# A change to a kernel

A Trainium2 kernel in raw Bass. Each change is traced through the code before it is run; then its result is given, and at the end why.

## The inputs

From the reference program:

~~~python
kernel_name = 'mk_seq_postln_d1_jaxref_r8_70a1f8'
_drawn_inputs = setup_inputs
def setup_inputs(seed: int=0):
    np.random.seed(seed)
    _w = jnp.asarray
    def _L0_attn_setup():
        import jax, jax.numpy as jnp
        import numpy as np
        LN_EPS = 1e-05
        key = jax.random.key(seed)
        ks = jax.random.split(key, 5)
        B, S, E, H = (4, 128, 128, 16)
        sd = E ** (-0.5)
        return {'x': jax.random.normal(ks[0], (B, S, E), jnp.float32), 'Wq': jax.random.normal(ks[1], (E, E), jnp.float32) * sd, 'Wk': jax.random.normal(ks[2], (E, E), jnp.float32) * sd, 'Wv': jax.random.normal(ks[3], (E, E), jnp.float32) * sd, 'bias_table': jax.random.normal(ks[4], (2 * S - 1, H), jnp.float32) * 0.02, 'ln_gamma': jnp.ones((E,), jnp.float32), 'ln_beta': jnp.zeros((E,), jnp.float32)}
    _L0_attn_in = _L0_attn_setup()
    def _L0_ffn_setup():
        import jax, jax.numpy as jnp
        import numpy as np
        B, T, D, FF, E, TOP_K = (8, 256, 128, 512, 8, 2)
        key = jax.random.key(seed)
        kx, kr, k1, k2 = jax.random.split(key, 4)
        x = jax.random.normal(kx, (B, T, D), dtype=jnp.float32)
        Wr = jax.random.normal(kr, (E, D), dtype=jnp.float32) * 0.02
        W1 = jax.random.normal(k1, (E, D, FF), dtype=jnp.float32) * 0.02
        W2 = jax.random.normal(k2, (E, FF, D), dtype=jnp.float32) * 0.02
        return {'x': x, 'Wr': Wr, 'W1': W1, 'W2': W2}
    _L0_ffn_in = _L0_ffn_setup()
    _d = {'L0_attn_x': _L0_attn_in['x'], 'L0_attn_Wq': _L0_attn_in['Wq'], 'L0_attn_Wk': _L0_attn_in['Wk'], 'L0_attn_Wv': _L0_attn_in['Wv'], 'L0_attn_bias_table': _L0_attn_in['bias_table'], 'L0_attn_ln_gamma': _L0_attn_in['ln_gamma'], 'L0_attn_ln_beta': _L0_attn_in['ln_beta'], 'L0_ffn_Wr': _L0_ffn_in['Wr'], 'L0_ffn_W1': _L0_ffn_in['W1'], 'L0_ffn_W2': _L0_ffn_in['W2']}
    _x0 = _d['L0_attn_x']
    _d['L0_attn_x'] = jax.random.normal(jax.random.fold_in(jax.random.key(seed), 1), (2, 1024, 128), dtype=_x0.dtype)
    del _x0
    return _d
def setup_inputs(seed=0):
    import zlib
    import numpy as np
    out = dict(_drawn_inputs(seed))
    spreads = {'L0_attn_ln_gamma': (1.0, 0.2), 'L0_attn_ln_beta': (0.0, 0.1)}
    factors = {}
    for name, (base, spread) in spreads.items():
        noise = np.random.default_rng([zlib.crc32(name.encode()), seed]).standard_normal(out[name].shape)
        drawn = base * np.exp(spread * noise) if base else spread * noise
        out[name] = jnp.asarray(drawn.astype(out[name].dtype))
    for name, factor in factors.items():
        out[name] = (out[name] * factor).astype(out[name].dtype)
    return out
~~~

## The kernel

This version passes the check below. Parts that the changes do not touch are left out, as marked.

~~~python
from contextlib import ExitStack
import numpy as np
import concourse.bass as bass
from concourse import mybir
F32 = mybir.dt.float32
BF16 = mybir.dt.bfloat16
I32 = mybir.dt.int32
U32 = mybir.dt.uint32
ALU = mybir.AluOpType
ACT = mybir.ActivationFunctionType
AX_X = mybir.AxisListType.X
P = 128
B, S, E = 2, 1024, 128
H = 16
D = E // H
N = B * S
NT = N // P
TABLE = 255
SCALE = float(E) ** -0.5
LN_EPS = 1e-5
NE, FF = 8, 512
CHUNK = 2 * N // NE
FC = FF // P
Q_PARTS = [0, 0, 0, 1, 1, 2]
K_PARTS = [0, 1, 2, 0, 1, 0]
ROWS = D * len(Q_PARTS)
MROWS = 3
HROWS = 64
PAIRS = H // 2
HALF = 512
GH = 4
NG = H // GH
KC = S // P
UNITS = B * (S // HALF) * NG
GROUP = 3
TILES = [(c, hh) for c in range(KC) for hh in range(GH)]
GROUPS = [TILES[i:i + GROUP] for i in range(0, len(TILES), GROUP)]
GPU = len(GROUPS)
RING = 4
ITER_UNITS = NG
ITERS = UNITS // ITER_UNITS
GPI = GPU * ITER_UNITS
ST = HALF // P
VW = 32
ROWF = E + 1
UNIT_DMAS = 7
ROUTE_UNIT = 1
ZROWS = 4
V_ITER = 17
CONST_STEPS = 21
SAFE = 36.0
def build(nc, x_rows, x_t, w_qkv_t, bias_toeplitz, bias_last, gamma, beta, wr_t, w1, w2, out):
    ctx = ExitStack()
    with ctx:
        def sb(name, shape, dt=F32):
            return ctx.enter_context(nc.sbuf_tensor(name, shape, dt))
        def psum(name, shape, dt=F32):
            return ctx.enter_context(nc.psum_tensor(name, shape, dt))
        def sem(name):
            return ctx.enter_context(nc.semaphore(name))
        q_op = nc.dram_tensor("q_op", (B, PAIRS, 2, ROWS, S), BF16, kind="Internal").ap()
        k_op = nc.dram_tensor("k_op", (B, PAIRS, 2, ROWS, S), BF16, kind="Internal").ap()
        m_op = nc.dram_tensor("m_op", (B, PAIRS, 2, MROWS, S), BF16, kind="Internal").ap()
        by_rank = nc.dram_tensor("by_rank", (NE * N, ROWF), F32, kind="Internal").ap()
        by_slot = nc.dram_tensor("by_slot", (2 * N, E), F32, kind="Internal").ap()
# ... lines 66 to 69 left out
        bound_max = sb("bound_max", [1, 1])
        is_safe = sb("is_safe", [1, 1], I32)
        row_max = sb("row_max", [P, GH * KC])
        neg_max = sb("neg_max", [GH * KC, 2, P])
# ... lines 74 to 85 left out
        ident = sb("ident", [P, P])
        ones = sb("ones", [P, P])
        tri = sb("tri", [P, P], BF16)
        ones_bf = sb("ones_bf", [P, P], BF16)
        zero_rows = sb("zero_rows", [B * H * MROWS, S], BF16)
        zero_fill = sb("zero_fill", [P, ZROWS * ROWF])
        vsum = sb("vsum", [P, B, 3, E])
        ubase = sb("ubase", [P, B, 3, E])
        corr_t = sb("corr_t", [P, B * NG, 2 * P])
        bias_out = sb("bias_out", [P, NT, E])
        q_g = [sb(f"q_g{i}", [P, 2, HALF], BF16) for i in range(2)]
        k_g = [sb(f"k_g{i}", [P, 2, S], BF16) for i in range(2)]
        v_g = [sb(f"v_g{i}", [P, KC, GH * VW]) for i in range(2)]
        probs = sb("probs", [P, RING, GROUP, HALF])
        out_t = [sb(f"out_t{i}", [P, HALF]) for i in range(2)]
        rden = sb("rden", [P, ST, GH])
        attn = sb("attn", [P, ST, E])
        y_ln = sb("y_ln", [P, ST, E])
        stats = sb("stats", [P, NT, 6])
        mv = sb("mv", [P, NT, 2])
        rstd = sb("rstd", [P, NT])
        var_eps = sb("var_eps", [P, NT])
        expo = sb("expo", [P, NT])
        pay = [sb(f"pay{k}", [P, ST, ROWF]) for k in range(2)]
        ids = sb("ids", [P, 2, NT], I32)
        x1_all = sb("x1_all", [P, NT, E])
        x1_t = sb("x1_t", [P, HALF])
        logits = sb("logits", [P, ST, NE])
        top8 = sb("top8", [P, ST, 8])
        idx8 = sb("idx8", [P, ST, 8], U32)
        idx_f = sb("idx_f", [P, 2, ST])
        vals = sb("vals", [P, 2, NT])
        iota8 = sb("iota8", [P, ST, NE])
        onehot = sb("onehot", [P, 2, ST, NE])
        mask = sb("mask", [P, ST, NE], BF16)
        carry = sb("carry", [P, NE])
        carry_bf = sb("carry_bf", [P, NE], BF16)
        mask_sum = sb("mask_sum", [P, NE])
        picked = sb("picked", [P, 2, ST, NE])
        rank = sb("rank", [P, 2, ST])
        row_idx = sb("row_idx", [P, 2, ST], I32)
        counts = sb("counts", [P, NE])
        ends = sb("ends", [P, NE])
        skips = sb("skips", [P, NE])
        slot_f = sb("slot_f", [P, 4 * NE])
        slot_j = sb("slot_j", [P, 4 * NE])
        slot_add = sb("slot_add", [P, NE - 1, 4 * NE])
        slot_row = sb("slot_row", [P, 4 * NE], I32)
        w_pair = sb("w_pair", [P, 2, NT])
        e_gap = sb("e_gap", [P, NT])
        gap = sb("gap", [P, NT])
        gidx = [sb(f"gidx{i}", [P, 4], I32) for i in range(2)]
        sidx = [sb(f"sidx{i}", [P, 4], I32) for i in range(2)]
        xg = [sb(f"xg{i}", [P, 4, ROWF]) for i in range(2)]
        w1_g = [sb(f"w1_g{i}", [P, FF]) for i in range(2)]
        w2_g = [sb(f"w2_g{i}", [P, FC, E]) for i in range(2)]
        xg_t = [xt_sb[:, i * CHUNK:(i + 1) * CHUNK] for i in range(2)]
        y_g = [xt_sb[:, (2 + i) * CHUNK:(3 + i) * CHUNK].rearrange("p (t d) -> p t d", d=E) for i in range(2)]
        y_t = resid[:, 0, :]
        h_t = [probs[:, 2 * i:2 * i + 2].rearrange("p r g n -> p (r g n)")[:, 0:FC * CHUNK]
               .rearrange("p (f n) -> p f n", f=FC) for i in range(2)]
        slots = v_aug[:].rearrange("p c n -> p (c n)")[:, 0:NT * 2 * E].rearrange("p (t n) -> p t n", t=NT)
        scores = [psum(f"scores{i}", [P, GROUP, HALF]) for i in range(2)]
        bank = [psum(f"bank{i}", [P, HALF]) for i in range(2)]
        const_step = sem("const_step")
        wx_loaded = [sem(f"wx_loaded{i}") for i in range(5)]
        aux_loaded = [sem(f"aux_loaded{i}") for i in range(6)]
        m_zeroed = sem("m_zeroed")
        rank_zeroed = sem("rank_zeroed")
        proj_ready = sem("proj_ready")
        part1_ready = sem("part1_ready")
        parts_ready = sem("parts_ready")
        parts_stored = [sem(f"parts_stored{b}") for b in range(B)]
        bound_ready = sem("bound_ready")
        bound_turned = sem("bound_turned")
        safe_known = sem("safe_known")
        max_loaded = sem("max_loaded")
        max_scores = sem("max_scores")
        max_taken = sem("max_taken")
        max_turned = sem("max_turned")
        max_step = sem("max_step")
        max_split = sem("max_split")
        max_stored = sem("max_stored")
        v_ready = sem("v_ready")
        v_copied = sem("v_copied")
        vsum_ready = sem("vsum_ready")
        base_ready = sem("base_ready")
        corr_ready = sem("corr_ready")
        corr_copied = sem("corr_copied")
        corr_turned = sem("corr_turned")
        bias_ready = sem("bias_ready")
        xb_ready = sem("xb_ready")
        operands_loaded = [sem(f"operands_loaded{i}") for i in range(2)]
        scores_ready = sem("scores_ready")
        probs_ready = sem("probs_ready")
        unit_done = sem("unit_done")
        out_copied = sem("out_copied")
        out_turned = sem("out_turned")
        out_read = sem("out_read")
        v_step = sem("v_step")
        var_ready = sem("var_ready")
        rstd_ready = sem("rstd_ready")
        g_step = sem("g_step")
# ... lines 189 to 200 left out
        e_ready = sem("e_ready")
# ... lines 202 to 204 left out
        gathered = [sem(f"gathered{i}") for i in range(2)]
        xg_turned = sem("xg_turned")
        xg_copied = sem("xg_copied")
        hidden_ready = sem("hidden_ready")
# ... lines 209 to 211 left out
        y_ready = sem("y_ready")
        slots_sent = [sem(f"slots_sent{i}") for i in range(2)]
        slots_loaded = [sem(f"slots_loaded{i}") for i in range(4)]
        out_ready = sem("out_ready")
        out_stored = sem("out_stored")
        settled = sem("settled")
        SETUP_SLOTS = [scores[i // 3][:, i % 3, :] for i in range(6)] + [bank[0][:], bank[1][:]]
        def settle(engine):
            engine.sem_inc(settled, 1)
        block = ctx.enter_context(nc.Block())
        @block.sync
        def _(sp):
# ... lines 224 to 237 left out
            sp.wait_ge(v_copied, 4)
            sp.wait_ge(const_step, CONST_STEPS)
            sp.wait_ge(safe_known, 1)
            with sp.If(sp.value_load(is_safe[:]) == 0):
                with sp.Fori(0, B) as b:
                    for g in range(NG):
                        for a in range(2):
                            rows = slice(a * HROWS, a * HROWS + ROWS)
                            for op, to in ((k_op, k_g[0]), (q_op, k_g[1])):
                                sp.dma_start(to[rows, :, :],
                                             op[bass.ds(b, 1), 2 * g:2 * g + 2, a].rearrange("o p r s -> r (o p) s")
                                             ).then_inc(max_loaded, 16)
                        sp.wait_ge(max_split, sp.snap(b * NG + g + 1))
                        for j in range(MROWS):
                            sp.dma_start(m_op[bass.ds(b, 1), 2 * g:2 * g + 2, :, j, :]
                                         .rearrange("o p a (t s) -> (o p a) t s", s=P),
                                         max_part[:, j, :]).then_inc(max_stored, 16)
                        sp.wait_ge(max_stored, sp.snap(b * (NG * MROWS * 16) + (g + 1) * MROWS * 16))
                    settle(sp)
            with sp.Fori(0, B) as b:
                with sp.Fori(0, S // HALF) as half:
                    for g in range(NG):
                        i = g % 2
                        sp.wait_ge(unit_done, sp.snap(b * (NG * S // HALF) + half * NG + g + 1))
                        qs = bass.ds(half * HALF, HALF)
                        for a in range(2):
                            rows = slice(a * HROWS, a * HROWS + ROWS)
                            mrows = slice(a * HROWS + ROWS, a * HROWS + ROWS + MROWS)
                            sp.dma_start(k_g[i][rows, :, :],
                                         k_op[bass.ds(b, 1), 2 * g:2 * g + 2, a].rearrange("o p r s -> r (o p) s")
                                         ).then_inc(operands_loaded[i], 16)
                            sp.dma_start(q_g[i][rows, :, :],
                                         q_op[bass.ds(b, 1), 2 * g:2 * g + 2, a, :, qs].rearrange("o p r s -> r (o p) s")
                                         ).then_inc(operands_loaded[i], 16)
                            sp.dma_start(q_g[i][mrows, :, :],
                                         m_op[bass.ds(b, 1), 2 * g:2 * g + 2, a, :, qs].rearrange("o p r s -> r (o p) s")
                                         ).then_inc(operands_loaded[i], 16)
                        sp.dma_start(v_g[i][:], v_aug[:, bass.ds(b * KC, KC), g * GH * VW:(g + 1) * GH * VW]
                                     ).then_inc(operands_loaded[i], 16)
            with sp.Fori(0, NE // 2) as c2:
                for i in range(2):
                    sp.wait_ge(chunk_done, sp.snap(c2 * 2 + i + 1))
                    sp.dma_start(w1_g[i][:], w1[bass.ds(c2 * 2 + i, 1)].rearrange("o d f -> d (o f)")
                                 ).then_inc(w_loaded[i], 16)
                    sp.dma_start(w2_g[i][:], w2[bass.ds(c2 * 2 + i, 1)].rearrange("o (c f) d -> f (o c) d", f=P)
                                 ).then_inc(w_loaded[i], 16)
            for i in range(2):
                sp.wait_ge(slots_sent[i], 64 * (NE // 2))
            slot_rows = by_slot.rearrange("(t p k) d -> p t (k d)", p=P, k=2)
            for i in range(4):
# ... lines 288 to 296 left out
        def _(pool):
            steps = [0]
            def step(ins):
                steps[0] += 1
                ins.then_inc(const_step, 1)
            step(nc.gpsimd.memset(zero_rows[:], 0.0))
            pool.wait_ge(const_step, 1)
            pool.dma_start(m_op.rearrange("b p a r s -> (b p a r) s"), zero_rows[:]).then_inc(m_zeroed, 16)
            step(nc.gpsimd.memset(ones[:], 1.0))
            step(nc.gpsimd.memset(ident[:], 0.0))
            step(nc.gpsimd.memset(ones_bf[:], 1.0))
            step(nc.gpsimd.memset(tri[:], 0.0))
            pool.wait_ge(const_step, 5)
            step(nc.gpsimd.affine_select(out=ident[:], in_=ident[:], compare_op=ALU.not_equal, fill=1.0, base=0,
                                         pattern=[[-1, P]], channel_multiplier=1))
# ... lines 312 to 318 left out
            step(nc.gpsimd.memset(va[:, KC:, :, D:VW], 0.0))
            pool.wait_ge(const_step, 13)
            step(nc.gpsimd.memset(va[:, :, :, D:D + 1], 1.0))
            step(nc.gpsimd.memset(expo[:], -0.5))
            step(nc.gpsimd.iota(iota8[:], pattern=[[0, ST], [1, NE]], base=0, channel_multiplier=0,
                                allow_small_or_imprecise_dtypes=True))
            step(nc.gpsimd.iota(ids[:], pattern=[[1, 2], [2 * P, NT]], base=0, channel_multiplier=2))
            step(nc.gpsimd.iota(slot_j[:], pattern=[[P, 4 * NE]], base=0, channel_multiplier=1,
                                allow_small_or_imprecise_dtypes=True))
            step(nc.gpsimd.memset(carry[:], 0.0))
            step(nc.gpsimd.memset(carry_bf[:], 0.0))
            step(nc.gpsimd.memset(zero_fill[:], 0.0))
            assert steps[0] == CONST_STEPS
            pool.wait_ge(const_step, CONST_STEPS)
            fill = by_rank.rearrange("(p f r) d -> p f (r d)", p=P, r=ZROWS)
            n_fill = fill.shape[1]
            for i in range(4):
                pool.dma_start(fill[:, i * n_fill // 4:(i + 1) * n_fill // 4, :],
                               zero_fill[:].unsqueeze(1).broadcast_to([P, n_fill // 4, ZROWS * ROWF])
                               ).then_inc(rank_zeroed, 16)
            pool.wait_ge(aux_loaded[1], 16)
            pool.wait_ge(aux_loaded[3], 16)
            nc.gpsimd.tensor_tensor(xb[:], xb[:], beta_bc[:].unsqueeze(1).broadcast_to([P, NT, E]), ALU.add
                                    ).then_inc(xb_ready, 1)
            pool.sem_inc(pay_free, 1)
            g_steps = [0]
            def own(ins, base=0):
                g_steps[0] += 1
                ins.then_inc(g_step, 1)
                pool.wait_ge(g_step, base + g_steps[0])
                settle(pool)
            def inverse_roots(n, base):
                own(nc.gpsimd.tensor_scalar(var_eps[:, 0:n], mv[:, 0:n, 1], LN_EPS, None, ALU.add), base)
                nc.gpsimd.tensor_tensor(rstd[:, 0:n], var_eps[:, 0:n], expo[:, 0:n], ALU.pow).then_inc(rstd_ready, 1)
            G_ITER = 6
            with pool.Fori(0, ITERS) as it:
                base = pool.snap(it * G_ITER)
                for k in range(2):
                    pool.wait_ge(var_ready, pool.snap(it * 2 + k + 1))
                    settle(pool)
                    inverse_roots(ST, base)
                pool.wait_ge(x1_ready, pool.snap(it + 1))
                settle(pool)
                nc.gpsimd.tensor_copy(pay[1][:, :, 0:E], pay[0][:, :, 0:E])
                nc.gpsimd.tensor_copy(x1_all[:, bass.ds(it * ST, ST), :], pay[0][:, :, 0:E])
                for k in range(2):
                    own(nc.gpsimd.tensor_copy(pay[k][:, :, E:E + 1].bitcast(I32),
                                              ids[:, k, bass.ds(it * ST, ST)].unsqueeze(2)), base)
                pool.wait_ge(rank_zeroed, 64)
                pool.wait_ge(rows_ready, pool.snap(it + 1))
                settle(pool)
                for k in range(2):
                    for t in range(ST):
                        pool.indirect_dma_start(out=by_rank, in_=pay[k][:, t, :], in_offset=None,
                                                out_offset=bass.IndirectOffsetOnAxis(ap=row_idx[:, k, t:t + 1], axis=0)
                                                ).then_inc(rows_sent, 16)
                pool.wait_ge(rows_sent, pool.snap(it * (2 * ST * 16) + 2 * ST * 16))
                settle(pool)
                own(nc.gpsimd.memset(var_eps[:, ST:ST + 1], 0.0), base)
                own(nc.gpsimd.memset(var_eps[:, ST:ST + 1], 0.0), base)
                pool.sem_inc(pay_free, 1)
                assert g_steps[0] == G_ITER
            g_steps[0] = G_ITER * ITERS
            def gather(i, c, base):
                own(nc.gpsimd.tensor_copy(gidx[i][:], slot_row[:, bass.ds(c * 4, 4)]), base)
                for t in range(4):
                    pool.indirect_dma_start(out=xg[i][:, t, :], out_offset=None, in_=by_rank,
                                            in_offset=bass.IndirectOffsetOnAxis(ap=gidx[i][:, t:t + 1], axis=0)
                                            ).then_inc(gathered[i], 16)
            def scatter(i, c, base):
                pool.wait_ge(y_ready, c + 1)
                settle(pool)
                own(nc.gpsimd.tensor_copy(sidx[i][:].unsqueeze(2), xg[i][:, :, E:E + 1].bitcast(I32)), base)
                for t in range(4):
                    pool.indirect_dma_start(out=by_slot, in_=y_g[i][:, t, :], in_offset=None,
                                            out_offset=bass.IndirectOffsetOnAxis(ap=sidx[i][:, t:t + 1], axis=0)
                                            ).then_inc(slots_sent[i], 16)
            pool.wait_ge(slots_known, 1)
            for i in range(2):
                gather(i, i, 0)
            before = g_steps[0]
            with pool.Fori(0, NE // 2 - 1) as c2:
                base = pool.snap(c2 * 4)
                for i in range(2):
                    c = pool.snap(c2 * 2 + i)
                    scatter(i, c, base)
                    gather(i, pool.snap(c + 2), base)
                assert g_steps[0] == before + 4
            g_steps[0] = before + 4 * (NE // 2 - 1)
            for i in range(2):
                scatter(i, NE - 2 + i, 0)
            for i in range(4):
                pool.wait_ge(var_ready, 2 * ITERS + i + 1)
                sl = slice(ST * i, ST * (i + 1))
                own(nc.gpsimd.tensor_scalar(var_eps[:, sl], mv[:, sl, 1], LN_EPS, None, ALU.add))
                nc.gpsimd.tensor_tensor(rstd[:, sl], var_eps[:, sl], expo[:, sl], ALU.pow).then_inc(rstd_ready, 1)
        @block.scalar
        def _(act):
            act.dma_start(xb[:], x_rows.rearrange("(t p) d -> p t d", p=P)).then_inc(aux_loaded[1], 16)
            act.dma_start(gamma_bc[:], gamma.broadcast_to([P, E])).then_inc(aux_loaded[2], 16)
            act.dma_start(beta_bc[:], beta.broadcast_to([P, E])).then_inc(aux_loaded[3], 16)
            act.dma_start(last_bc[:], bias_last.broadcast_to([P, E])).then_inc(aux_loaded[4], 16)
            act.dma_start(wr_sb[:], wr_t).then_inc(aux_loaded[5], 16)
            for i in range(8):
                b, t, th = i // 4, i % 2, i // 2 % 2
                act.wait_ge(proj_ready, i + 1)
                nc.scalar.copy(part[0][:, t, b * S + th * HALF:b * S + (th + 1) * HALF], SETUP_SLOTS[i]
                               ).then_inc(part1_ready, 1)
            for i in range(4):
                act.wait_ge(v_ready, i + 1)
                nc.scalar.copy(v_aug[:, 4 * i:4 * i + 4, :].rearrange("p c (h w) -> p c h w", w=VW)[:, :, :, 0:D],
                               SETUP_SLOTS[i].rearrange("p (c h d) -> p c h d", c=4, d=D)).then_inc(v_copied, 1)
            with act.Fori(0, ITERS) as it:
                for n in range(GPI):
                    size = len(GROUPS[n % GPU])
                    act.wait_ge(scores_ready, act.snap(it * GPI + n + 1))
                    nc.scalar.activation(probs[:, n % RING, 0:size, :], scores[n % 2][:, 0:size, :], ACT.Exp,
                                         scale=SCALE).then_inc(probs_ready, 1)
            act.wait_ge(gap_ready, 1)
            nc.scalar.activation(e_gap[:], gap[:], ACT.Exp).then_inc(e_ready, 1)
            with act.Fori(0, NE // 2) as c2:
                for i in range(2):
                    for f in range(FC):
                        act.wait_ge(hidden_ready, act.snap(c2 * (2 * FC) + i * FC + f + 1))
                        nc.scalar.activation(h_t[i][:, f, :], SETUP_SLOTS[f], ACT.Gelu).then_inc(gelu_done, 1)
        @block.tensor
        def _(pe):
            pe.sem_inc(unit_done, 2)
            pe.sem_inc(chunk_done, 2)
            pe.wait_ge(wx_loaded[4], 16)
            for i in range(8):
                b, t, th = i // 4, i % 2, i // 2 % 2
                if t == 0:
                    pe.wait_ge(wx_loaded[2 * b + th], 16)
                tok = b * S + th * HALF
                nc.tensor.matmul(SETUP_SLOTS[i], wqkv_sb[:, t * E:(t + 1) * E], xt_sb[:, tok:tok + HALF],
                                 start=True, stop=True).then_inc(proj_ready, 1)
            pe.wait_ge(bound_ready, 1)
            pe.wait_ge(const_step, CONST_STEPS)
            nc.tensor.matmul(SETUP_SLOTS[4][0:1, 0:P], bound[:], ident[:], start=True, stop=True
                             ).then_inc(bound_turned, 1)
            for i in range(4):
                pe.wait_ge(parts_ready, i + 1)
                for c in range(4):
                    tok = (4 * i + c) * P
                    last = nc.tensor.matmul(SETUP_SLOTS[i][:, c * E:(c + 1) * E], xt_sb[:, tok:tok + P],
                                            wqkv_sb[:, 2 * E:3 * E], start=True, stop=True)
                last.then_inc(v_ready, 1)
            pe.wait_ge(const_step, CONST_STEPS)
            pe.wait_ge(safe_known, 1)
            for b in range(B):
                pe.wait_ge(vsum_ready, b + 1)
                last = nc.tensor.matmul(SETUP_SLOTS[4 + b][:, 0:3 * E], ones[:],
                                        vsum[:, b].rearrange("p k e -> p (k e)"), start=True, stop=True)
            last.then_inc(base_ready, 1)
            pe.wait_ge(aux_loaded[0], 16)
            pe.wait_ge(aux_loaded[5], 16)
            pe.wait_ge(v_copied, 4)
            for b in range(B):
                for g in range(NG):
                    n = b * NG + g
                    pe.wait_ge(parts_ready, 8) if n == 0 else None
                    if n >= 2:
                        pe.wait_ge(corr_copied, n - 1)
                    for hh in range(GH):
                        h = GH * g + hh
                        o = bank[n % 2][32 * hh:32 * hh + VW, :]
                        nc.tensor.matmul(o[:, 0:2 * P], v_aug[:, b * KC + KC - 1, h * VW:(h + 1) * VW], toep[:, h, :],
                                         start=True, stop=False)
                        last = nc.tensor.matmul(o[:, 0:P], v_aug[:, b * KC + KC - 2, h * VW:(h + 1) * VW],
                                                toep[:, h, P:2 * P], start=False, stop=True)
                    last.then_inc(corr_ready, 1)
            for b in range(B):
# ... lines 492 to 500 left out
            def score_group(n, i, k, u):
                if k == 0:
                    pe.wait_ge(operands_loaded[i], u)
                for j, (c, hh) in enumerate(GROUPS[k]):
                    pair, a = hh // 2, hh % 2
                    rows = slice(a * HROWS, (a + 1) * HROWS)
                    last = nc.tensor.matmul(scores[n % 2][:, j, :], k_g[i][rows, pair, c * P:(c + 1) * P],
                                            q_g[i][rows, pair, :], start=True, stop=True)
                last.then_inc(scores_ready, 1)
            def value_group(n, i, k):
                for j, (c, hh) in enumerate(GROUPS[k]):
                    last = nc.tensor.matmul(bank[i][32 * hh:32 * hh + VW, :], v_g[i][:, c, hh * VW:(hh + 1) * VW],
                                            probs[:, n % RING, j, :], start=(c == 0), stop=(c == KC - 1))
                if k == GPU - 1:
                    last.then_inc(unit_done, 1)
            def turn_outputs(u, it, wait):
                i = u % 2
                pe.wait_ge(out_copied, wait)
                for st in range(ST):
                    last = nc.tensor.transpose(bank[i][:, st * P:(st + 1) * P], out_t[i][:, st * P:(st + 1) * P],
                                               ident[:])
                last.then_inc(out_turned, 1)
            def turn_x1(it, units_read):
                pe.wait_ge(x1_ready, it + 1)
                pe.wait_ge(out_read, units_read + 1)
                for t in range(ST):
                    last = nc.tensor.transpose(bank[0][:, t * P:(t + 1) * P], pay[0][:, t, 0:E], ident[:])
                last.then_inc(x1_turned, 1)
            def route_logits(it):
                pe.wait_ge(x1_t_copied, it + 1)
                for t in range(ST):
                    last = nc.tensor.matmul(bank[0][:, t * NE:(t + 1) * NE], x1_t[:, t * P:(t + 1) * P], wr_sb[:],
                                            start=True, stop=True)
                last.then_inc(logits_ready, 1)
            def route_ranks(it):
                pe.wait_ge(mask_ready, it + 1)
                for t in range(ST):
                    o = bank[0][:, t * NE:(t + 1) * NE]
                    nc.tensor.matmul(o, ones_bf[:], carry_bf[:], start=True, stop=False)
                    for s in range(t):
                        nc.tensor.matmul(o, ones_bf[:], mask[:, s, :], start=False, stop=False)
                    last = nc.tensor.matmul(o, tri[:], mask[:, t, :], start=False, stop=True)
                last.then_inc(ranks_ready, 1)
            def unit(u, it, hooks=(), ahead=True):
                i = u % 2
                hooks = dict(hooks)
                for k in range(GPU):
                    n = u * GPU + k
                    pe.wait_ge(probs_ready, it * GPI + n + 1)
                    if k + 2 < GPU:
                        score_group(n + 2, i, k + 2, None)
                    elif ahead:
                        nu = u + 1
                        score_group(n + 2, nu % 2, k + 2 - GPU,
# ... lines 555 to 562 left out
                    if k in hooks:
                        hooks[k]()
            with pe.If(pe.value_load(is_safe[:]) == 0):
                with pe.Fori(0, B * NG) as n:
                    pe.wait_ge(max_loaded, pe.snap(n * 64 + 64))
                    for j in range(GH * KC):
# ... lines 569 to 571 left out
                        for c in range(2):
                            last = nc.tensor.matmul(scores[j % 2][:, c, :], k_g[1][rows, pair, st * P:(st + 1) * P],
                                                    k_g[0][rows, pair, c * HALF:(c + 1) * HALF], start=True, stop=True)
                        last.then_inc(max_scores, 1)
                    pe.wait_ge(max_taken, pe.snap(n * (GH * KC) + GH * KC + 2))
                    nc.tensor.transpose(bank[0][0:GH * KC, 0:P], row_max[:], ident[:]).then_inc(max_turned, 1)
            pe.wait_ge(operands_loaded[0], UNIT_DMAS * 16)
            for k in range(2):
                for_k = GROUPS[k]
                for j, (c, hh) in enumerate(for_k):
                    pair, a = hh // 2, hh % 2
                    rows = slice(a * HROWS, (a + 1) * HROWS)
                    last = nc.tensor.matmul(scores[k][:, j, :], k_g[0][rows, pair, c * P:(c + 1) * P],
                                            q_g[0][rows, pair, :], start=True, stop=True)
                last.then_inc(scores_ready, 1)
            unit(0, 0)
            unit(1, 0)
            with pe.Fori(0, ITERS - 1) as it_reg:
                it = pe.snap(it_reg)
                unit(2, it)
# ... lines 592 to 595 left out
            unit(2, ITERS - 1)
            unit(3, ITERS - 1, ahead=False)
            turn_outputs(3, ITERS - 1, UNITS)
            turn_x1(ITERS - 1, UNITS)
# ... lines 600 to 602 left out
            pe.wait_ge(rows_ready, ITERS)
            nc.tensor.matmul(bank[0][:, 0:NE], ones_bf[:], carry_bf[:], start=True, stop=True).then_inc(counts_ready, 1)
            def turn_rows(i, c, n):
                pe.wait_ge(gathered[i], n)
                for t in range(4):
                    last = nc.tensor.transpose(bank[i][:, t * P:(t + 1) * P], xg[i][:, t, 0:E], ident[:])
                last.then_inc(xg_turned, 1)
            def first_product(i, c, n):
                pe.wait_ge(w_loaded[i], n)
                pe.wait_ge(xg_copied, c + 1)
                for f in range(FC):
                    nc.tensor.matmul(SETUP_SLOTS[f], w1_g[i][:, f * P:(f + 1) * P], xg_t[i], start=True, stop=True
                                     ).then_inc(hidden_ready, 1)
            def second_product(i, c, n):
                pe.wait_ge(gelu_done, n)
                for f in range(FC):
                    last = nc.tensor.matmul(SETUP_SLOTS[4], w2_g[i][:, f, :], h_t[i][:, f, :],
                                            start=(f == 0), stop=(f == FC - 1))
                last.then_inc(chunk_done, 1)
            def turn_y(c):
                pe.wait_ge(y_copied, c + 1)
                for t in range(4):
                    last = nc.tensor.transpose(SETUP_SLOTS[5][:, t * P:(t + 1) * P], y_t[:, t * P:(t + 1) * P], ident[:])
                last.then_inc(y_turned, 1)
            def chunk(i, c, last=False):
                if not last:
                    n = 1 - i
                    turn_rows(n, c + 1, c * 32 + (64 + 32 * i))
                    second_product(i, c, c * FC + FC)
                    first_product(n, c + 1, c * 16 + (32 + 16 * i))
                else:
                    second_product(i, c, c * FC + FC)
                turn_y(c)
            pe.wait_ge(slots_known, 1)
            turn_rows(0, 0, 64)
            first_product(0, 0, 32)
            with pe.Fori(0, NE // 2 - 1) as c2:
                for i in range(2):
                    chunk(i, pe.snap(c2 * 2 + i))
            chunk(0, NE - 2)
            chunk(1, NE - 1, last=True)
        @block.vector
        def _(dve):
# ... lines 646 to 648 left out
            def own(ins, base=0):
                steps[0] += 1
                ins.then_inc(v_step, 1)
                dve.wait_ge(v_step, base + steps[0])
# ... lines 653 to 660 left out
            for i in range(8):
                b, t, th = i // 4, i % 2, i // 2 % 2
                tok = slice(b * S + th * HALF, b * S + (th + 1) * HALF)
                ins = nc.vector.tensor_reduce(part_max[:, t, 2 * b + th:2 * b + th + 1], part[0][:, t, tok], AX_X,
                                              ALU.max, apply_absolute_value=True)
            own(ins)
            own(nc.vector.tensor_reduce(qk_max[:], part_max[:], AX_X, ALU.max))
# ... lines 668 to 672 left out
            nc.vector.tensor_scalar(is_safe[:], bound_max[:], SAFE / (SCALE * 1.01), None, ALU.is_le
                                    ).then_inc(safe_known, 1)
            dve.wait_ge(const_step, CONST_STEPS)
            for b in range(B):
                dve.wait_ge(v_copied, 2 * (b + 1))
# ... lines 678 to 684 left out
            for b in range(B):
                own(nc.vector.tensor_tensor(ubase[:, b], SETUP_SLOTS[4 + b][:, 0:3 * E].rearrange("p (k e) -> p k e", k=3),
                                            last_bc[:].unsqueeze(1).broadcast_to([P, 3, E]), ALU.mult))
            for n in range(B * NG):
                dve.wait_ge(corr_ready, n + 1)
# ... lines 690 to 700 left out
            dve.wait_ge(safe_known, 1)
            with dve.If(dve.value_load(is_safe[:]) == 0):
                with dve.Fori(0, B * NG) as n:
                    for j in range(GH * KC):
                        dve.wait_ge(max_scores, dve.snap(n * (GH * KC) + j + 1))
# ... lines 706 to 720 left out
            def read_unit(u, it):
                i = u % 2
                dve.wait_ge(unit_done, it * ITER_UNITS + u + 3)
                nc.vector.tensor_copy(out_t[i][:], bank[i][:]).then_inc(out_copied, 1)
                dve.wait_ge(out_turned, it * ITER_UNITS + u + 1)
                turned = bank[i][:].rearrange("p (t h w) -> p t h w", t=ST, w=VW)
                own(nc.vector.reciprocal(rden[:], turned[:, :, :, D]), base[0])
                nc.vector.tensor_tensor(
                    attn[:, :, u * GH * D:(u + 1) * GH * D].rearrange("p t (h d) -> p t h d", d=D),
                    turned[:, :, :, 0:D], rden[:].unsqueeze(3).broadcast_to([P, ST, GH, D]), ALU.mult
                ).then_inc(out_read, 1)
            base = [0]
            def statistics(src, n, at=0):
                for t in range(n):
                    ins = nc.vector.bn_stats(stats[:, at + t, :], src(t))
                own(ins, base[0])
                settle(dve)
                for t in range(n):
                    ins = nc.vector.bn_aggr(mv[:, at + t, :], stats[:, at + t, :])
                ins.then_inc(var_ready, 1)
            def normalise(out_ap, src, n, at=0):
                for t in range(n):
                    ins = nc.vector.tensor_scalar(out_ap(t), src(t), mv[:, at + t, 0:1], rstd[:, at + t:at + t + 1],
                                                  ALU.subtract, ALU.mult)
                return ins
            def layer_norms(it):
                dve.wait_ge(out_read, it * ITER_UNITS + ITER_UNITS + 1)
                own(nc.vector.tensor_tensor(attn[:], attn[:], bias_out[:, bass.ds(it * ST, ST), :], ALU.add), base[0])
                statistics(lambda t: attn[:, t, :], ST)
                dve.wait_ge(rstd_ready, it * 2 + 1)
                own(normalise(lambda t: y_ln[:, t, :], lambda t: attn[:, t, :], ST), base[0])
                own(nc.vector.tensor_tensor(y_ln[:], y_ln[:], gamma_bc[:].unsqueeze(1).broadcast_to([P, ST, E]),
                                            ALU.mult), base[0])
                own(nc.vector.tensor_tensor(y_ln[:], y_ln[:], xb[:, bass.ds(it * ST, ST), :], ALU.add), base[0])
                statistics(lambda t: y_ln[:, t, :], ST)
                dve.wait_ge(rstd_ready, it * 2 + 2)
                dve.wait_ge(pay_free, it + 1)
                normalise(lambda t: pay[0][:, t, 0:E], lambda t: y_ln[:, t, :], ST).then_inc(x1_ready, 1)
            def route(it):
# ... lines 760 to 762 left out
                own(nc.vector.tensor_copy(logits[:], bank[0][:, 0:ST * NE].rearrange("p (t e) -> p t e", e=NE)), base[0])
                settle(dve)
                for t in range(ST):
                    ins = nc.vector.max(top8[:, t, :], logits[:, t, :])
                own(ins, base[0])
                settle(dve)
                for t in range(ST):
                    ins = nc.vector.max_index(idx8[:, t, :], top8[:, t, :], logits[:, t, :])
                own(ins, base[0])
                nc.vector.tensor_copy(vals[:, :, bass.ds(it * ST, ST)], top8[:, :, 0:2].rearrange("p t k -> p k t"))
                own(nc.vector.tensor_copy(idx_f[:], idx8[:, :, 0:2].rearrange("p t k -> p k t")), base[0])
                for k in range(2):
                    ins = nc.vector.tensor_tensor(onehot[:, k], iota8[:],
                                                  idx_f[:, k].unsqueeze(2).broadcast_to([P, ST, NE]), ALU.is_equal)
                own(ins, base[0])
                nc.vector.tensor_tensor(mask[:], onehot[:, 0], onehot[:, 1], ALU.add).then_inc(mask_ready, 1)
# ... lines 779 to 791 left out
            read_unit(0, 0)
            before = steps[0]
            with dve.Fori(0, ITERS - 1) as it_reg:
                it = dve.snap(it_reg)
                base[0] = dve.snap(it_reg * V_ITER)
# ... lines 797 to 801 left out
                route(it)
                assert steps[0] - before == V_ITER, steps[0] - before
            steps[0] = before + V_ITER * (ITERS - 1)
            base[0] = 0
            for u in range(1, 4):
# ... lines 807 to 817 left out
            own(nc.vector.tensor_reduce(slot_f[:], slot_add[:].rearrange("p e j -> p j e"), AX_X, ALU.add))
            nc.vector.tensor_tensor(slot_row[:], slot_f[:], slot_j[:], ALU.add).then_inc(slots_known, 1)
            nc.vector.tensor_tensor(gap[:], vals[:, 1], vals[:, 0], ALU.subtract).then_inc(gap_ready, 1)
            dve.wait_ge(e_ready, 1)
            own(nc.vector.tensor_scalar(gap[:], e_gap[:], 1.0, None, ALU.add))
            own(nc.vector.reciprocal(w_pair[:, 0], gap[:]))
            own(nc.vector.tensor_tensor(w_pair[:, 1], w_pair[:, 0], e_gap[:], ALU.mult))
            def copy_rows(i, c):
                dve.wait_ge(xg_turned, c + 1)
                nc.vector.tensor_copy(xg_t[i], bank[i][:]).then_inc(xg_copied, 1)
            def copy_y(i, c, first=False):
                dve.wait_ge(chunk_done, c + 3)
                nc.vector.tensor_copy(y_t, SETUP_SLOTS[4]).then_inc(y_copied, 1)
                dve.wait_ge(y_turned, c + 1)
                if not first:
                    dve.wait_ge(slots_sent[i], c * 32 - 32 * i)
                nc.vector.tensor_copy(y_g[i], SETUP_SLOTS[5].rearrange("p (t d) -> p t d", d=E)).then_inc(y_ready, 1)
            copy_rows(0, 0)
            for c in range(2):
                copy_rows(1 - c, c + 1)
                copy_y(c, c, first=True)
            with dve.Fori(1, NE // 2 - 1) as c2:
                for i in range(2):
                    c = dve.snap(c2 * 2 + i)
                    copy_rows(1 - i, dve.snap(c2 * 2 + i + 1))
                    copy_y(i, c)
            copy_rows(1, NE - 1)
            copy_y(0, NE - 2)
            copy_y(1, NE - 1)
            def tile_of(t):
                return x1_all[:, t, :]
            for q in range(4):
                dve.wait_ge(slots_loaded[q], 16)
# ... lines 851 to 861 left out
_SHAPES = [("out_0_dram", (N, E))]
def kernel(**inputs):
    import concourse.bacc as bacc
    from concourse.bass_utils import run_bass_kernel_spmd as run
    nc = bacc.Bacc("TRN2", target_bir_lowering=False, num_devices=1)
    x = np.asarray(inputs["L0_attn_x"]).reshape(N, E)
# ... lines 868 to 882 left out
    args = [nc.dram_tensor(n, a.shape, mybir.dt.from_np(a.dtype), kind="ExternalInput").ap() for n, a in arrays.items()]
    out = nc.dram_tensor("out_y", (N, E), F32, kind="ExternalOutput").ap()
    build(nc, *args, out)
    r = run(nc, [arrays], core_ids=[0])
    return r.results[0]["out_y"].reshape(B, S, E)
~~~

## The check

Each version is built for the chip and then run in the instruction-level simulator with its race detector on. The run must end, and the outputs must be finite and agree with the reference within bounds. A version can fail by a data race, a semaphore race, a deadlock, NaN or inf, wrong values, a read of memory that it has not written, or a refusal by the build. The simulator fills memory that was never written with NaN and refuses most reads of bytes that still belong to an earlier tile. The race detector takes semaphore waits and drains, with what follows from them, as order. Queue order serves between TensorE's matmuls and transposes, except in the row-tile case below; on another engine it does not order a compute instruction's write after an earlier compute instruction's read, whatever the distance. It also counts as data races, when nothing orders them, two engines on one PSUM bank and 32-partition quadrant, reads included; two matmuls from different row tiles of one tiling mode into one bank and quadrant; and two Pool instructions in which different Q7 cores both read or both write the same 16 partitions, the cores being counted from each operand's start partition. A wait on an engine's compute instruction covers its earlier compute instructions. Most reads of SBUF or PSUM bytes last written under another tensor's name are refused, padding included.

## Change 1, to the kernel above

~~~diff
--- before.py
+++ after.py
@@ -134,7 +134,9 @@
         w_pair = sb("w_pair", [P, 2, NT])
         e_gap = sb("e_gap", [P, NT])
         gap = sb("gap", [P, NT])
+        act_spare = sb("act_spare", [P, 1])
         gidx = [sb(f"gidx{i}", [P, 4], I32) for i in range(2)]
+        slot_to = sb("slot_to", [P, 4 * NE], I32)
         sidx = [sb(f"sidx{i}", [P, 4], I32) for i in range(2)]
         xg = [sb(f"xg{i}", [P, 4, ROWF]) for i in range(2)]
         w1_g = [sb(f"w1_g{i}", [P, FF]) for i in range(2)]
@@ -379,34 +381,51 @@
                 pool.sem_inc(pay_free, 1)
                 assert g_steps[0] == G_ITER
             g_steps[0] = G_ITER * ITERS
-            def gather(i, c, base):
-                own(nc.gpsimd.tensor_copy(gidx[i][:], slot_row[:, bass.ds(c * 4, 4)]), base)
+            def gather(i):
                 for t in range(4):
                     pool.indirect_dma_start(out=xg[i][:, t, :], out_offset=None, in_=by_rank,
                                             in_offset=bass.IndirectOffsetOnAxis(ap=gidx[i][:, t:t + 1], axis=0)
                                             ).then_inc(gathered[i], 16)
-            def scatter(i, c, base):
+            def take_slots(i, c):
+                return nc.gpsimd.tensor_copy(slot_to[:, bass.ds(c * 4, 4)].unsqueeze(2), xg[i][:, :, E:E + 1].bitcast(I32))
+            def scatter(i, c):
                 pool.wait_ge(y_ready, c + 1)
                 settle(pool)
-                own(nc.gpsimd.tensor_copy(sidx[i][:].unsqueeze(2), xg[i][:, :, E:E + 1].bitcast(I32)), base)
                 for t in range(4):
                     pool.indirect_dma_start(out=by_slot, in_=y_g[i][:, t, :], in_offset=None,
                                             out_offset=bass.IndirectOffsetOnAxis(ap=sidx[i][:, t:t + 1], axis=0)
                                             ).then_inc(slots_sent[i], 16)
+            def work_off(i, c, sent, base, turned=True, ahead=True):
+                if turned:
+                    pool.wait_ge(xg_turned, c + 2)
+                pool.wait_ge(slots_sent[i], sent)
+                settle(pool)
+                if turned:
+                    take_slots(1 - i, c + 1)
+                if ahead:
+                    nc.gpsimd.tensor_copy(gidx[1 - i][:], slot_row[:, bass.ds((c + 3) * 4, 4)])
+                own(nc.gpsimd.tensor_copy(sidx[i][:], slot_to[:, bass.ds(c * 4, 4)]), base)
+                if ahead:
+                    gather(1 - i)
+                scatter(i, c)
             pool.wait_ge(slots_known, 1)
+            nc.gpsimd.tensor_copy(gidx[0][:], slot_row[:, 0:4])
+            own(nc.gpsimd.tensor_copy(gidx[1][:], slot_row[:, 4:8]))
             for i in range(2):
-                gather(i, i, 0)
+                gather(i)
+            pool.wait_ge(xg_turned, 1)
+            take_slots(0, 0)
+            own(nc.gpsimd.tensor_copy(gidx[0][:], slot_row[:, 8:12]))
+            gather(0)
             before = g_steps[0]
-            with pool.Fori(0, NE // 2 - 1) as c2:
-                base = pool.snap(c2 * 4)
+            with pool.Fori(0, NE // 2 - 2) as c2:
+                base = pool.snap(c2 * 2)
                 for i in range(2):
-                    c = pool.snap(c2 * 2 + i)
-                    scatter(i, c, base)
-                    gather(i, pool.snap(c + 2), base)
-                assert g_steps[0] == before + 4
-            g_steps[0] = before + 4 * (NE // 2 - 1)
-            for i in range(2):
-                scatter(i, NE - 2 + i, 0)
+                    work_off(i, pool.snap(c2 * 2 + i), pool.snap(c2 * 64), base)
+                assert g_steps[0] == before + 2
+            g_steps[0] = before + 2 * (NE // 2 - 2)
+            for c in range(NE - 4, NE):
+                work_off(c % 2, c, c // 2 * 64, 0, turned=c + 1 < NE, ahead=c + 3 < NE)
             for i in range(4):
                 pool.wait_ge(var_ready, 2 * ITERS + i + 1)
                 sl = slice(ST * i, ST * (i + 1))
@@ -436,6 +455,8 @@
                                          scale=SCALE).then_inc(probs_ready, 1)
             act.wait_ge(gap_ready, 1)
             nc.scalar.activation(e_gap[:], gap[:], ACT.Exp).then_inc(e_ready, 1)
+            act.wait_ge(const_step, CONST_STEPS)
+            nc.scalar.activation(act_spare[:], ones[:, 0:1], ACT.Gelu)
             with act.Fori(0, NE // 2) as c2:
                 for i in range(2):
                     for f in range(FC):
~~~

### Trace

1. The hunks, in order.
 - Declarations: new `act_spare` [P,1] F32 (4 bytes per partition) and `slot_to` [P,32] I32 (128 bytes).
 - Pool helpers: `gather(i)` loses its index copy. `scatter(i, c)` loses the copy of row ids out of `xg[i]`. `take_slots` puts those ids in `slot_to`. `work_off` waits on `xg_turned` and `slots_sent[i]`, copies to `slot_to`, `gidx[1-i]` and `sidx[i]`, gathers ahead, then scatters.
 - Pool main part: both index copies first, gathers 0 and 1, then ids of chunk 0 and gather 2. A loop of 2 trips follows, then four unrolled chunks 4..7. Semaphores touched include `g_step`, `gathered`, `slots_sent`, `xg_turned`.
 - ACT: a wait on `const_step` and a Gelu of `ones[:, 0:1]` into `act_spare`.
 - No PSUM bank changes hands.

2. Space and legality. Growth is 132 bytes before padding, and the total cannot be formed because some declarations are left out. The new Pool copies are SBUF to SBUF, I32 to I32. `slot_to[:, ds].unsqueeze(2)` is [128,4,1], and `xg[i][:, :, E:E+1].bitcast(I32)` is [128,4,1]. `gidx`, `sidx` and the slices of `slot_row` and `slot_to` are [128,4]. Row ids stay under 4096 and slot rows under 16384, so even a pass through fp32 keeps them exact. All start at partition 0 over 128 partitions, so each Q7 core meets only its own 16.

3. Which chunks are gathered? Before the loop: 0 into `xg[0]`, 1 into `xg[1]`, 2 into `xg[0]` with columns 8:12. `work_off(c)` gathers c+3 into `xg[1-i]`: c=0 gives 3 in xg[1], c=1 gives 4 in xg[0], c=2 gives 5, c=3 gives 6. Unrolled c=4 has c+3=7<8 and gives 7 in xg[1]; c=5, 6, 7 give none. All eight are gathered once, each with matching parity. In the loop the highest slice of `slot_row` is (3+3)*4 = 24..27, and at c=4 it is 28..31, inside 32 columns.

4. Is chunk 0 still needed when `gather(0)` overwrites `xg[0]` with chunk 2? Its readers are the PE transposes and `take_slots(0, 0)`. PE's `turn_rows(0, 0, 64)` waits `gathered[0]` >= 64 and its last transpose raises `xg_turned` to 1. Pool waits for that 1, so the transposes are finished and chunk 0 has landed before the ids are read. `take_slots` has no increment, but the next Pool copy goes through `own`, and a wait on an engine's compute instruction covers its earlier compute instructions. Both Pool copies are complete before the gather starts.

5. The same question inside `work_off`. At c=0 it waits `xg_turned` >= 2. PE's chunk(0,0) runs `turn_rows(1, 1, 64)`, which makes the count 2, so chunk 1 is landed and turned. `take_slots(1, 1)` reads it, `own` on the `sidx[0]` copy covers it, then chunk 3 enters xg[1]. Middle trip c=3: wait 5, which is the turn of chunk 4 in xg[0]; chunk 6 then enters xg[0]. At c=4 the wait is 6, the turn of chunk 5 in xg[1]. Last turned case c=6: wait 8, supplied by PE chunk 6 with `turn_rows(1, 7, ...)`. For c=7 `turned` is False, so nothing asks for a ninth turn.

6. Could a gather rewrite `gidx` while an earlier gather reads it? `gidx[1-i]` was last read by the gather of chunk c+1. `xg_turned` >= c+2 follows PE's wait on the full count of `gathered[1-i]`, so that DMA is finished. The Trainium skill's DMA page makes the full completion count the point at which data has landed, and this chain carries that count to Pool. The preamble rewrite of `gidx[0]` has the same chain through `xg_turned` 1.

7. `sidx[i]` was formerly rewritten after `y_ready`; now it is rewritten earlier. The scatter of chunk c-2 may still be reading it. `work_off` waits `slots_sent[i]` >= c//2*64. For c=0, 1 this is 0; for c=2, 3 it is `c2 * 64` = 64, one scatter of four DMAs at 16; c=4, 5 give 128; c=6, 7 give 192. Each is exactly all previous scatters on that parity, and none newer has been issued, so no other increment can meet it. The total reaches 256, SP's `64 * (NE // 2)`.

8. Who writes `slot_to` before its read? Columns 0..3 come from the preamble `take_slots(0, 0)`. `work_off(c)` reads columns 4c..4c+3, written by `take_slots` in `work_off(c-1)` and finished by that call's `own`. The unwaited `take_slots(1-i, c+1)` beside it writes 4c+4..4c+7, disjoint. At c=7 columns 28..31 were filled in c=6. No column is written twice, so no write-after-read exists there.

9. Could `gathered` counts be confused now that more gathers run ahead? PE's chunk c waits c*32 + 64 + 32i: c=0 on [1] 64, c=1 on [0] 128, c=2 on [1] 128, c=3 on [0] 192. The second batch on `gathered[0]` is issued only after `xg_turned` 1, so after the wait for 64 was met. Each later batch on a parity likewise follows the turn of the preceding chunk on that parity. Each semaphore has only one batch in flight.

10. Is there a cycle in the waits? Pool's `work_off(c)` now needs PE to turn chunk c+1 before it scatters chunk c. PE turns c+1 at the head of its chunk c, needing only the gather from `work_off(c-2)` and completion of `turn_y(c-1)`. `turn_y(c-1)` needs `y_copied` c, which DVE raises in `copy_y(c-1)` before its own wait on `slots_sent`. DVE reaches that call after `copy_y(c-2)`, whose wait is for scatter c-4. Pool has issued everything through c-1 by the time it stands in `work_off(c)`, scatter c-4 included. For c=1: PE needs gather 2 (issued in the preamble) and `y_copied` 1; DVE's first two chunks have no `slots_sent` wait. At c=7, PE and DVE need no more gathers and the scatter follows `y_ready` 8. Followed back, every chain of waits leads to an earlier chunk.

11. Counts on `g_step`. After the iterations, `g_steps` is 24. The two preamble `own` calls make 26 = `before`. Trip 0 waits 27 and 28; trip 1 has `base` 2 and waits 29 and 30. The counter is reset to 26 + 2*2 = 30, the four unrolled calls wait 31..34, and the norm tail continues from 35. The copies without `own` do not increment, so they add nothing.

12. Does DVE's write of `y_g[i]` still stand clear of the scatter that reads it? `copy_y` keeps its wait c*32 - 32i, and `scatter` keeps `pool.wait_ge(y_ready, c + 1)`. Removing the id copy from `scatter` removes no wait on y data; the `sidx` copy is complete through `own` before the DMA issue. The gather in flight beside it reads `by_rank` and writes `xg`, while the scatter writes `by_slot`.

13. ACT. `ones` is written by a Pool memset counted in `const_step`, and the wait for 21 precedes the read; PE's printed use only reads it. Gelu(1) is finite. `act_spare` is written once and read by nobody. The e_gap activation keeps its own increment, and the hidden-layer Gelus keep their waits. The wait for 21 was already satisfiable long before, so it cannot stall.

14. Weighing: no fault was found in ordering, counts or initialisation. The riskiest new access is the early overwrite of `xg[1-i]` by the gather of chunk c+3, and of `gidx[1-i]` by the copy before it. It is closed by `pool.wait_ge(xg_turned, c + 2)` with the `own` on the `sidx[i]` copy. The early `sidx[i]` write is closed by `pool.wait_ge(slots_sent[i], sent)`. The forecast is that the version passes.

Verdict before the run: it passes the check (chance of passing: 90 in 100).

### Result

The version passed the check.

## Why change 1 passed

A near version failed with a data race:

~~~text
RaceCondition: Single-core race (core 0)
WRITE(gap) without proper synchronization with prior op READ(gap) which is Activation instruction #195, but this WRITE is only synchronized with Activation instructions through #194.
Prior Instruction I-1115 : ACT Activation out=[dt.float32@act_spare_set:[[1, 128], [1, 1]]] in=[dt.float32@gap_set:[[16, 128], [1, 1]], 0, 1, 0] func=ActivationFunctionType.Gelu 
[cut]
~~~

From that version to this one:

~~~diff
--- before.py
+++ after.py
@@ -456,5 +456,6 @@
             act.wait_ge(gap_ready, 1)
             nc.scalar.activation(e_gap[:], gap[:], ACT.Exp).then_inc(e_ready, 1)
-            nc.scalar.activation(act_spare[:], gap[:, 0:1], ACT.Gelu)
+            act.wait_ge(const_step, CONST_STEPS)
+            nc.scalar.activation(act_spare[:], ones[:, 0:1], ACT.Gelu)
             with act.Fori(0, NE // 2) as c2:
                 for i in range(2):
~~~

The easiest place to break is the added Gelu on ACT, because it carries no increment. The near version let it read `gap[:, 0:1]`. DVE waits only for `dve.wait_ge(e_ready, 1)` and then overwrites `gap` with `own(nc.vector.tensor_scalar(gap[:], e_gap[:], 1.0, None, ALU.add))`. `e_ready` is raised by the Exp, which comes before the Gelu, and a wait on an engine's compute instruction covers its earlier compute instructions, not later ones. The message says so: the prior READ(gap) is Activation instruction #195, while the WRITE is synchronized only through #194. That #194 is the Exp is likely; the message prints only the number.

Here the Gelu reads `ones[:, 0:1]`. Pool's counted memset fills it, `act.wait_ge(const_step, CONST_STEPS)` orders that write before the read, and no printed line writes `ones` later. The last read of `gap` on ACT is again the Exp, which `e_ready` covers. `act_spare` has one writer and no printed reader, so the missing increment exposes nothing.

The deciding rule, that a wait on a compute instruction covers it and its engine's earlier compute instructions but not later ones, comes from the check and the message. The passing run supports the new operand; chip behaviour was not run.

The trace in hindsight. Step 13 decides the added Gelu: `ones` is filled behind the wait for 21, and `act_spare` is "read by nobody". It never asks what DVE does to `gap` after `e_ready`, so the hazard shown by the near run is avoided in the code but not named. Steps 4 to 7 close the early rewrites of `xg`, `gidx` and `sidx`. Recounted, the `slots_sent` waits are 0, 64, 128 and 192 for successive pairs of chunks, and the `g_step` waits are 27 to 30 in the loop and 31 to 34 after it. The pass agrees with steps 7, 10 and 11 on counts and progress. Step 2 left the space total open because of left-out declarations; the build settles it.

To carry over. When an instruction without an increment is added after one whose semaphore releases another engine, check whether that engine then overwrites any operand of the added instruction. The earlier instruction's semaphore does not cover the later read.
